# A change to a kernel

A Trainium2 kernel in raw Bass. Each change is traced through the code before it is run; then its result is given, and at the end why.

## The inputs

The reference program's inputs, by name, type and shape:

~~~text
x: float32 [12500, 64]
src: int32 [212500]
dst: int32 [212500]
edge_attr_16: float32 [212500, 16]
L0_gnn_enc_W: float32 [64, 64]
L0_gnn_enc_b: float32 [64]
L0_gnn_msg_W1: float32 [3, 144, 64]
L0_gnn_msg_b1: float32 [3, 64]
L0_gnn_msg_W2: float32 [3, 64, 64]
L0_gnn_msg_b2: float32 [3, 64]
L0_gnn_gru_Wih: float32 [3, 64, 192]
L0_gnn_gru_Whh: float32 [3, 64, 192]
L0_gnn_gru_bih: float32 [3, 192]
L0_gnn_gru_bhh: float32 [3, 192]
L0_gnn_ro_W1: float32 [64, 64]
L0_gnn_ro_b1: float32 [64]
L0_gnn_ro_W2: float32 [64, 64]
L0_gnn_ro_b2: float32 [64]
~~~

## The kernel

This version passes the check below. Parts that the changes do not touch are left out, as marked.

~~~python
import concourse.bass as bass
from concourse import mybir
from contextlib import ExitStack
F32 = mybir.dt.float32
BF16 = mybir.dt.bfloat16
I32 = mybir.dt.int32
U32 = mybir.dt.uint32
ALU = mybir.AluOpType
ACT = mybir.ActivationFunctionType
AX = mybir.AxisListType
LAYERS = 3
HID = 64
EDGE_DIM = 16
NODES = 12500
EDGES = 212500
EDGE_TILES = 8
STEP = EDGE_TILES * 128
STEPS = -(-EDGES // STEP)
WINDOW = 96
KEDGE = WINDOW + 1 + EDGE_DIM
GROUP = 4
GROUPS = STEPS // GROUP
BLOCKS = 2
RUN = EDGE_TILES // BLOCKS
PAIR = 2 * HID
HOT = WINDOW + 2
LOADS = 16 * (1 + GROUP)
REACH = 48
AHEAD = 22
ROWS = BLOCKS * REACH
LOOP_STEPS = 8
LOOPS = STEPS // LOOP_STEPS
CHUNK = 468
CPART = CHUNK // 4
CHUNKS = -(-NODES // CHUNK)
LOOPED = CHUNKS - 1
HALF = LOOP_STEPS // 2
NPAD = CHUNKS * CHUNK
NWIN = NPAD + WINDOW
MAX_PASSES = NODES // WINDOW + 1
LAST_NODES = NODES - (CHUNKS - 1) * CHUNK
LAST_PARTS = -(-LAST_NODES // 8) * 2
NLAST = (CHUNKS - 1) * CHUNK + LAST_PARTS * 4
END_PARTS = 96
END = NLAST - 2 * END_PARTS
SPANS = [(c * CHUNK, CHUNK // 4, 4) for c in range(CHUNKS - 1)] + [((CHUNKS - 1) * CHUNK, (END - (CHUNKS - 1) * CHUNK) // 4, 4), (END, END_PARTS, 2)]
FAST_CHUNKS = len(SPANS)
END_STAGES = [[(FAST_CHUNKS - 1, j) for j in range(LOOP_STEPS)],
              [(FAST_CHUNKS - 1, 0), (FAST_CHUNKS - 2, 5), (FAST_CHUNKS - 1, 1), (FAST_CHUNKS - 1, 2), (FAST_CHUNKS - 2, 6),
               (FAST_CHUNKS - 1, 3), (FAST_CHUNKS - 1, 4), (FAST_CHUNKS - 2, 7), (FAST_CHUNKS - 1, 5), (FAST_CHUNKS - 1, 6), (FAST_CHUNKS - 1, 7)]]
GATHER_SLOTS = LOOP_STEPS
LAST_EDGES = EDGES - (STEPS - 1) * STEP
LAST_TILES = -(-LAST_EDGES // 128)
LAST_ROWS = LAST_EDGES - (LAST_TILES - 1) * 128
assert STEPS == GROUP * GROUPS and LAST_TILES == RUN + 1
SHORT = 16 * (EDGE_TILES - LAST_TILES)
CREDIT = GATHER_SLOTS
ROW_SLOTS = 4
PAIRS = CHUNKS // 2
X_PIECES = [(0, 1), (1, 4), (4, 9), (9, 14)]
ENC_PAIRS = PAIRS + 1
RANGES_AFTER = 10
WEIGHTS = 16
ONES = 6
assert CHUNKS == 2 * PAIRS + 1 and LOOPED == LOOPS
GRU_OPS = 6
NORM_OPS = 9
EPS = 1e-5
def build(nc, io):
    with ExitStack() as ctx:
        def sb(name, shape, dt=F32):
            return ctx.enter_context(nc.sbuf_tensor(name, shape, dt))
        def sem(name):
            return ctx.enter_context(nc.semaphore(name))
        p_tab = [nc.dram_tensor(f"p_tab{l}", [NPAD, HID], F32).ap() for l in range(LAYERS)]
        q_tab = [nc.dram_tensor(f"q_tab{l}", [NWIN, HID], F32).ap() for l in range(LAYERS)]
        rel_tab = nc.dram_tensor("rel_tab", [BLOCKS, STEPS * 128], F32).ap()
# ... lines 78 to 130 left out
        apart = sb("apart", [128, 1])
        state = sb("state", [128, NWIN])
        sums = sb("sums", [128, NWIN + 4])
        x_halves = sums[:, 0:ENC_PAIRS * CHUNK]
        idx_all = sb("idx_all", [128, STEPS, EDGE_TILES], U32)
        idx = [sb(f"idx{h}", [128, HALF, EDGE_TILES], U32) for h in range(2)]
# ... lines 137 to 159 left out
        folds = sb("folds", [128, BLOCKS, PAIR])
        counts_all = sb("counts", [128, 2 * CHUNK], BF16)
        counts = [counts_all[:, s * GROUP * BLOCKS * 34:(s + 1) * GROUP * BLOCKS * 34].rearrange("p (b c) -> p b c", c=34) for s in range(2)]
        chunk = counts_all[:].bitcast(F32)[:, 0:CHUNK]
        chunk_sum = sb("chunk_sum", [128, CHUNK])
        zr = sb("zr", [128, CHUNK])
        n_hi = sb("n_hi", [128, CHUNK])
        zdiff = sb("zdiff", [128, CHUNK])
        h_next = sb("h_next", [128, CHUNK])
        spots = zdiff[0:STEPS // 2, 0:2 * STEPS].rearrange("p (k s) -> p k s", k=2)
        units = h_next[:, 0:128]
        rn, npre, diff = n_hi[0:HID, :], zdiff[0:HID, :], h_next[0:HID, :]
        stage = sb("stage", [CPART, 2, 4, HID])
        enc_stage = [p_src_all[0:CPART, 4 + 2 * s:6 + 2 * s].rearrange("p a g f -> p (a g f)").rearrange(
            "p (h t j f) -> p h t j f", h=2, t=2, j=4) for s in range(2)]
        hid = sb("hid", [HID + 1, CHUNK])
        x_rows = sb("x_rows", [CPART, 4, HID])
        y = sb("y", [CPART, 4, HID])
# ... lines 178 to 186 left out
        bank = [ctx.enter_context(nc.psum_tensor(f"bank{i}", [128, 512], F32)) for i in range(5)]
# ... lines 188 to 190 left out
        work_ps = ctx.enter_context(nc.psum_tensor("work_ps", [128, 3 * EDGE_TILES * HID], F32))
# ... lines 192 to 199 left out
        spots_ps = sum_ps[:, 256:256 + HOT]
        row_ps = sum_ps[:, 256 + HOT:257 + HOT]
        count_ps = sum_ps[0:34, 128:128 + WINDOW]
        consts = sem("consts")
        dst_in = sem("dst_in")
        steps_in = sem("steps_in")
        weights_in = sem("weights_in")
        extremes = sem("extremes")
        reduced = sem("reduced")
        ranges_ps = sem("ranges_ps")
        setup = sem("setup")
        vw_ps = sem("vw_ps")
        vw_sb = sem("vw_sb")
        zero_rows = sem("zero_rows")
        zeroed = sem("zeroed")
        cleared = sem("cleared")
        sums_clear = sem("sums_clear")
        state_in = sem("state_in")
        bias_ready = sem("bias_ready")
        enc_bias_ps = sem("enc_bias_ps")
        enc_bias = sem("enc_bias")
        idx_all_in = sem("idx_all_in")
        first_in = sem("first_in")
        first_done = sem("first_done")
        rel_stored = sem("rel_stored")
        apart_done = sem("apart_done")
        prepared = sem("prepared")
        edges_in = [sem(f"edges_in{s}") for s in range(2)]
        rows_in = [sem(f"rows_in{s}") for s in range(2)]
        ahead_in = [sem(f"ahead_in{s}") for s in range(2)]
        windows_clear = sem("windows_clear")
        shifted = sem("shifted")
        ranged = sem("ranged")
        bias_rows = sem("bias_rows")
        hot_t_made = sem("hot_t_made")
        mixed = sem("mixed")
        with_edge = sem("with_edge")
# ... lines 237 to 268 left out
        enc_ps = sem("enc_ps")
        enc_h = sem("enc_h")
        gates_ps = sem("gates_ps")
        zr_ready = sem("zr_ready")
# ... lines 273 to 284 left out
        def done(k):
            return k + (CREDIT + 1)
        def slot_free(k, slots=2):
            return k + (CREDIT + 1 - slots)
        def single_free(k):
            return k + CREDIT
        def arrivals(k, s, each, slots=2):
            return (k - s) * (each // slots) + each
        def cols(c):
            return bass.ds(c * CHUNK, CHUNK)
        def before(l, c):
            return c + l * CHUNKS
        def stored_before(l, c):
            return 32 * (c + CHUNKS * l + ENC_PAIRS // 2)
        def all_stored(eng, l, chunks=CHUNKS):
            eng.wait_ge(stored[0], 32 * (chunks * l + ENC_PAIRS // 2))
            if l == 0:
                eng.wait_ge(stored[1], 32 * (ENC_PAIRS // 2))
        def enc_rows(table, i):
            rows = table.rearrange("(c p j) f -> p c (j f)", p=CPART, j=4)
            return rows[:, i::ENC_PAIRS]
        def settle(eng):
            eng.sem_inc(pace, 1)
        def load_flags(eng):
            eng.wait_ge(windows, 1)
            return (eng.value_load(flags[0:1, 0:1], min_val=1, max_val=MAX_PASSES),
                    eng.value_load(flags[0:1, 1:2], min_val=0, max_val=STEPS + MAX_PASSES))
        def run_slow(eng, l, passes, lead=None, front=None, back=None, trail=None, chunk_begin=None,
                     chunk_stage=None, end_pass=None, end_passes=None):
            k0 = 0 if l == 0 else passes * (l * STEPS)
            last = k0 + passes * STEPS - 1
            def part(what, i, k, g, j):
                if what:
                    n = i * LOOP_STEPS + j
                    what(l, n, k + n, (g[0] + n, g[1]), j % GATHER_SLOTS)
            def round_of_steps(i, k, g, first=False, final=False):
                for j in range(LOOP_STEPS):
                    if j + 2 < LOOP_STEPS or not final:
                        part(lead, i, k, g, j + 2)
                    if j + 1 < LOOP_STEPS or not final:
                        part(front, i, k, g, j + 1)
                    if j or not first:
                        part(trail, i, k, g, j - 1)
                    part(back, i, k, g, j)
            with eng.Fori(0, passes) as w:
                k = k0 + w * STEPS
                part(lead, 0, k, (0, 0), 0)
                part(lead, 0, k, (0, 0), 1)
                part(front, 0, k, (0, 0), 0)
                round_of_steps(0, k, (0, 0), first=True)
                with eng.Fori(1, LOOPS - 1) as i:
                    round_of_steps(i, k, (0, 0))
                round_of_steps(LOOPS - 1, k, (0, 0), final=True)
                part(trail, LOOPS - 1, k, (0, 0), LOOP_STEPS - 1)
                if end_pass:
                    end_pass(l, w, k + (STEPS - 1))
            if end_passes:
                end_passes(l)
            if chunk_stage:
                with eng.Fori(0, LOOPED) as c:
                    chunk_begin(l, c)
                    for j in range(LOOP_STEPS):
                        chunk_stage(l, j, c, last)
                chunk_begin(l, LOOPED)
                for j in range(LOOP_STEPS):
                    chunk_stage(l, j, LOOPED, last)
        def chunk_stages(m):
            i, j = m // LOOP_STEPS, m % LOOP_STEPS
            if i == 0:
                return []
            if i < LOOPS - 1:
                return [(i - 1, j)]
            if j < HALF:
                return [(i - 1, 2 * j), (i - 1, 2 * j + 1)]
            return ([(i, 0), (i, 1), (i, 2)], [(i, 3), (i, 4), (i, 5)], [(i, 6), (i, 7), (i + 1, 0), (i + 1, 1), (i + 1, 2)],
                    [(i + 1, 3), (i + 1, 4)])[j - HALF]
        def last_of(l, c):
            return l * STEPS + (8 * c + 7 if c < LOOPS - 1 else STEPS - HALF - 1 if c == LOOPS - 1 else
                                STEPS - HALF if c == LOOPS else STEPS - 1)
        def nth(l, c):
            return c + l * FAST_CHUNKS
        def wide(c):
            return SPANS[c][1] * SPANS[c][2]
        def span_rows(table, c):
            at, p, each = SPANS[c]
            return table[at:at + p * each].rearrange("(p j) f -> p j f", j=each)
        def nodes_of(c):
            return slice(SPANS[c][0], SPANS[c][0] + wide(c))
        def results_of(c):
            return (bank[0] if c == LOOPS else n_ps)[0:SPANS[c][1], 0:SPANS[c][2] * HID]
        def group_bases(eng, kind, g):
            return nc.values_load_multi_w_load_instructions(
                base_i[0:1, GROUP * g:GROUP * (g + 1)], engines=(kind,), min_val=0, max_val=NODES,
                skip_runtime_bounds_check_because="base_i is a destination, at most NODES")[1]
        def parts(c):
            return LAST_PARTS if isinstance(c, int) and c == CHUNKS - 1 else CPART
        def chunk_rows(table, c, n=CPART):
            rows = table.rearrange("(c p j) f -> c p j f", p=CPART, j=4)
            return rows[bass.ds(c, 1), 0:n].rearrange("o p j f -> (o p) j f")
        enc_ps_of = [(sum_ps, zr_ps), (n_ps, pq_ps)]
        def pq_view(ps, n=CPART):
            return ps[0:n, :].rearrange("p (j t f) -> p j t f", j=4, t=2)
        block = ctx.enter_context(nc.Block())
        @block.sync
        def _(sp):
            sp.dma_start(enc_wt[HID:128], io["enc_wt"]).then_inc(enc_in, 16)
            sp.dma_start(w1_nodes[HID:128], io["w1_nodes"]).then_inc(enc_in, 16)
            for q in range(len(X_PIECES)):
                piece = slice(X_PIECES[q][0] * CHUNK, X_PIECES[q][1] * CHUNK)
                sp.dma_start(x_halves[:, piece], io["x_halves"][:, piece]).then_inc(x_in[q], 16)
            sp.dma_start(dst_steps, io["dst_steps"]).then_inc(steps_in, 16)
# ... lines 396 to 398 left out
            for i in range(ENC_PAIRS):
                halves = 2 if i + ENC_PAIRS < CHUNKS else 1
                sp.wait_ge(enc_staged, i + 1)
                settle(sp)
                for t, table in enumerate((p_tab[0], q_tab[0][0:NPAD, :])):
                    sp.dma_start(enc_rows(table, i), enc_stage[i % 2][:, 0:halves, t].rearrange("p h j f -> p h (j f)")).then_inc(stored[i % 2], 16)
            sp.wait_ge(first_done, 1)
# ... lines 406 to 408 left out
            sp.wait_ge(zeroed, 1)
            sp.dma_start(q_tab[0][NPAD:NWIN, :], zeros[0:WINDOW, 0:HID]).then_inc(zero_rows, 16)
            for l in range(1, LAYERS):
                sp.dma_start(q_tab[l][NLAST:NWIN, :].rearrange("(p j) f -> p j f", j=2),
                             zeros[0:(NWIN - NLAST) // 2, 0:2 * HID].rearrange("p (j f) -> p j f", j=2)).then_inc(zero_rows, 16)
            passes, slow = load_flags(sp)
            def lead(l, m, k, g, s):
                if s % HALF == 0:
                    h = s // HALF
                    sp.wait_ge(added, done(k) - (HALF + 1))
                    settle(sp)
                    sp.dma_start(idx[h][:], io["src"][:, bass.ds(m, HALF), :]).then_inc(idx_in[h], 16)
            def front(l, m, k, g, s):
                s = s % 2
                if isinstance(m, int) and m == 0:
                    all_stored(sp, l)
                sp.wait_ge(combined, slot_free(k))
                settle(sp)
                sp.dma_start(pick[s][WINDOW + 1:KEDGE, :].rearrange("f (t p) -> f t p", p=128),
                             io["edge_s"][bass.ds(m, 1)].rearrange("o (t f) p -> f (o t) p", f=EDGE_DIM)).then_inc(edge_in[s], 16)
                base = sp.value_load(base_i[0:1, bass.ds(m, 1)], min_val=0, max_val=NODES)
                sp.dma_start(source[0:WINDOW, l, s, :], q_tab[l][bass.ds(base, WINDOW), :]).then_inc(edge_in[s], 16)
            def end_pass(l, w, k):
                sp.sem_inc(pass_read, 1)
                sp.wait_ge(windows, (passes + 1) * l + w + 2)
                settle(sp)
            def end_passes(l):
                sp.wait_ge(windows, (passes + 1) * (l + 1) + 1)
                settle(sp)
            def chunk_begin(l, c):
                pass
            def chunk_stage(l, j, c, last):
                if l == LAYERS - 1 and j == 2:
                    sp.wait_ge(norm, c * NORM_OPS + 1)
                    settle(sp)
                    sp.dma_start(x_rows[0:parts(c)], chunk_rows(io["x_pad"], c, parts(c))).then_inc(xr_in, 16)
            sp.wait_ge(cleared, ONES)
            sp.wait_ge(zero_rows, 16 * LAYERS)
            sp.wait_ge(rel_stored, 16 * BLOCKS)
            def group_inputs(n, g):
                if n >= 2:
                    sp.wait_ge(mixed, GROUP * (n - 1))
                sp.dma_start(attrs[n % 2], io["edge_k"][g].rearrange("q (s p) -> q s p", p=128)).then_inc(edges_in[n % 2], 16)
                wide = GROUP * 128
                for b in range(BLOCKS):
                    sp.dma_start(hot_rows[n % 2][REACH * b:REACH * (b + 1), :],
                                 rel_tab[b:b + 1, wide * g:wide * (g + 1)].to_broadcast([REACH, wide])).then_inc(rows_in[n % 2], 16)
            def group_windows(l, n, g):
                bases = group_bases(sp, mybir.EngineType.SP, g)
                for j in range(GROUP):
                    here = q_tab[l][bass.ds(bases[j], REACH), :]
                    pairs = bass.AP(here.tensor, here.offset, [[HID, REACH], [1, PAIR]])
                    sp.dma_start(windows_of[GROUP * (n % 2) + j][0:REACH, 0:PAIR], pairs).then_inc(edges_in[n % 2], 16)
            def shift_counts(c):
                sp.wait_ge(kept, last_of(0, c) + 1)
                first = max(SPANS[c][0], 1)
                end = nodes_of(c).stop
                sp.dma_start(state[34:35, first:end], state[33:34, first - 1:end - 1]).then_inc(shifted, 16)
            def fast_rows(c):
                if c:
                    sp.wait_ge(norm, (c - 1) * NORM_OPS + 1)
                sp.dma_start(x_rows[0:SPANS[c][1], 0:SPANS[c][2]], span_rows(io["x_pad"], c)).then_inc(xr_in, 16)
            with sp.If(slow == 0):
                sp.wait_ge(windows_clear, 1)
                for l in range(LAYERS):
                    n0 = GROUPS * l
                    for g in range(2):
                        group_inputs(n0 + g, g)
                    if l == 1:
                        shift_counts(FAST_CHUNKS - 1)
                    all_stored(sp, l, FAST_CHUNKS)
                    for g in range(2):
                        group_windows(l, n0 + g, g)
                    for g in range(2, GROUPS):
                        group_inputs(n0 + g, g)
                        group_windows(l, n0 + g, g)
                        if l == LAYERS - 1 and g % 2:
                            fast_rows(g // 2 - 1)
                        if l == 0 and g % 2:
                            shift_counts(g // 2 - 1)
                    if l == 0:
                        shift_counts(LOOPED - 1)
                        shift_counts(LOOPED)
                for c in range(GROUPS // 2 - 1, FAST_CHUNKS):
                    fast_rows(c)
            with sp.Else():
                for l in range(LAYERS):
                    run_slow(sp, l, passes, lead, front, None, None, chunk_begin, chunk_stage, end_pass, end_passes)
        @block.gpsimd
        def _(pool):
            nc.gpsimd.memset(ident[:], 1.0).then_inc(consts, 1)
            nc.gpsimd.iota(iota_i[:], pattern=[[1, HOT]], base=-1, channel_multiplier=0)
            nc.gpsimd.iota(row_i[:], pattern=[[0, 1]], base=0, channel_multiplier=1)
            final = (LOOPS - 1) * LOOP_STEPS
            nc.gpsimd.iota(stair_i[:, 0:final], pattern=[[CHUNK, LOOPS - 1], [0, LOOP_STEPS]], base=0, channel_multiplier=0)
            for first, end, node in ((final, final + HALF, (LOOPS - 1) * CHUNK), (final + HALF, final + HALF + 1, LOOPS * CHUNK),
                                     (final + HALF + 1, STEPS, END)):
                nc.gpsimd.iota(stair_i[:, first:end], pattern=[[0, end - first]], base=node, channel_multiplier=0)
            nc.gpsimd.iota(rungs_i[:], pattern=[[WINDOW, MAX_PASSES]], base=0, channel_multiplier=0)
# ... lines 508 to 529 left out
            for n, rows in enumerate(ones):
                if n:
                    pool.wait_ge(cleared, n)
                nc.gpsimd.memset(rows, 1.0).then_inc(cleared, 1)
            nc.gpsimd.memset(state[0:HID, :], 0.0).then_inc(cleared, 1)
            passes, slow = load_flags(pool)
            def lead(l, m, k, g, s):
                h = s // HALF
                if s % HALF == 0:
                    pool.wait_ge(idx_in[h], arrivals(k, s, 16, LOOP_STEPS))
                pool.wait_ge(added, slot_free(k, GATHER_SLOTS))
                settle(pool)
                short = isinstance(m, int) and m == STEPS - 1
                for t in range(LAST_TILES if short else EDGE_TILES):
                    rows = LAST_ROWS if short and t == LAST_TILES - 1 else 128
                    pool.indirect_dma_start(
                        out=p_src[s][0:rows, t, :], out_offset=None, in_=p_tab[l][0:NODES, :],
                        in_offset=bass.IndirectOffsetOnAxis(ap=idx[h][0:rows, s % HALF, t:t + 1], axis=0)).then_inc(gathered[s], 16)
            def end_pass(l, w, k):
                pool.wait_ge(added, done(k))
                settle(pool)
                each = 16 * EDGE_TILES * STEPS // GATHER_SLOTS
                pool.inc_swdge_sem(gathered, [each] * (GATHER_SLOTS - 1) + [each - SHORT], mode="sub")
                pool.sem_inc(pass_read, 1)
# ... lines 554 to 571 left out
        def _(pe):
# ... lines 573 to 611 left out
            def lead(l, m, k, g, s):
                s = s % 2
                pe.wait_ge(hot_t_ready, done(k))
                pe.wait_ge(pick_ready, single_free(k))
                for g in range(EDGE_TILES):
                    last = nc.tensor.transpose(hott_ps[0:WINDOW, g * 128:(g + 1) * 128], hot_t[s][:, g, :], ident[:])
                last.then_inc(flipped, 1)
            def front(l, m, k, g, s):
                s = s % 2
                pe.wait_ge(pick_ready, done(k))
                pe.wait_ge(edge_in[s], arrivals(k, s, 32))
                pe.wait_ge(added, slot_free(k))
                for g in range(EDGE_TILES):
                    last = nc.tensor.matmul(pre_ps[s][:, g, :], pick[s][0:KEDGE, g * 128:(g + 1) * 128],
                                            source[0:KEDGE, l, s, :], start=True, stop=True)
                last.then_inc(combined, 1)
            def back(l, m, k, g, s):
                s = s % 2
                pe.wait_ge(hot_ready, done(k))
                pe.wait_ge(msg_ready, done(k))
                pe.wait_ge(summed, single_free(k))
                for g in range(EDGE_TILES):
                    last = nc.tensor.matmul(sum_ps[0:HID + 1, 0:WINDOW], msg[s][:, g, :], hot[s][:, g, :],
                                            start=(g == 0), stop=(g == EDGE_TILES - 1))
                last.then_inc(scattered, 1)
            def chunk_begin(l, c):
                n, w = before(l, c), 4 * parts(c)
                pe.wait_ge(chunk_h_in, n + 1)
                if l == LAYERS - 1:
                    pe.wait_ge(hid_ready, c + 1)
                if l == 0:
                    settle(pe)
                    nc.tensor.matmul(n_ps[HID:128, 0:w], enc_w[HID:128, :], chunk[HID:128, 0:w],
                                     start=True, stop=True).then_inc(enc_ps, 1)
                    pe.wait_ge(enc_h, c + 1)
                for ps, g in ((zr_ps, 0), (n_ps, 2 * HID)):
                    nc.tensor.matmul(ps[:, 0:w], gate_w[HID:128, l, g:g + 128], chunk[HID:128, 0:w], start=True, stop=False)
            def chunk_stage(l, j, c, last):
                n, w = before(l, c), 4 * parts(c)
                if j == 0:
                    pe.wait_ge(chunk_in, n + 1)
# ... lines 653 to 655 left out
                if j == 3:
                    pe.wait_ge(gru, GRU_OPS * (n + 1) + 1)
                    if l < LAYERS - 1:
                        pe.wait_ge(staged, n + 1)
                        hn = h_next[:, 0:w].rearrange("q (p j) -> q j p", j=4)
                        for q in range(4):
                            end = nc.tensor.matmul(pq_ps[0:parts(c), q * 128:(q + 1) * 128], hn[HID:128, q, :],
                                                   w1_nodes[HID:128, l + 1, :], start=True, stop=True)
                        end.then_inc(projected, 1)
# ... lines 665 to 668 left out
                if j == 4 and l == LAYERS - 1:
# ... lines 670 to 672 left out
                    for q in range(4):
                        end = nc.tensor.matmul(pq_ps[0:parts(c), q * HID:(q + 1) * HID], hv[:, q, :], ro_w2b[:],
                                               start=True, stop=True)
                    end.then_inc(y_ps, 1)
            def mix(k):
                l, m, n, s = k // STEPS, k % STEPS, k // GROUP, k % GROUP
                if s == 0:
                    pe.wait_ge(edges_in[n % 2], LOADS * (n // 2 + 1))
                    pe.wait_ge(ahead_in[n % 2], 16 * GROUP * (n // 2 + 1))
                    pe.wait_ge(hot_t_made, n + 1)
                if m == 0:
                    pe.wait_ge(bias_rows, 48 * (l + 1))
                nc.tensor.matmul(edge_ps[k % 2], attrs[n % 2][:, s, :], w1_edges[:, l, :], start=True, stop=True)
                nc.tensor.matmul(node_ps[k % 2], hot_rows[n % 2][0:ROWS + 1, s * 128:(s + 1) * 128],
                                 windows_of[k % (2 * GROUP)][0:ROWS + 1, :], start=True, stop=True).then_inc(mixed, 1)
            def spread_step(k):
                l, n, s = k // STEPS, k // GROUP, k % GROUP
                pe.wait_ge(folded, k + 1)
                if l == 0:
                    for b in range(BLOCKS):
                        nc.tensor.matmul(count_ps, counts[n % 2][:, s * BLOCKS + b, :], hot_ones[n % 2][:, s * BLOCKS + b, 1:WINDOW + 1],
                                         start=(b == 0), stop=(b == BLOCKS - 1))
                for b in range(BLOCKS):
                    last = nc.tensor.matmul(fold_ps, folds[:, b, :], hot_all[n % 2][:, s * BLOCKS + b, 1:WINDOW + 1],
                                            start=(b == 0), stop=(b == BLOCKS - 1))
                last.then_inc(spread_out, 1)
            def early_gates(l, c):
                pe.wait_ge(staged, min(nth(l, c), (LAYERS - 1) * FAST_CHUNKS))
                if l == LAYERS - 1:
                    pe.wait_ge(hid_ready, c)
                for ps, g in ((zr_ps, 0), (n_ps, 2 * HID)):
                    nc.tensor.matmul(ps[:, 0:wide(c)], gate_w[:, l, g:g + 128], state[:, nodes_of(c)], start=True, stop=False)
            def late_gates(l, c):
                w = wide(c)
                if l == 0:
                    pe.wait_ge(staged, nth(l, c))
                    pe.wait_ge(enc_h, LOOPS + 1)
                pe.wait_ge(chunk_in, nth(l, c) + 1)
                for ps, g in ((zr_ps, 0), (n_ps, 2 * HID)):
                    end = nc.tensor.matmul(ps[:, 0:w], sum_w[:, l, g:g + 128], chunk_sum[:, 0:w], start=(l == 0), stop=(l > 0))
                if l == 0:
                    pe.wait_ge(shifted, 16 * (c + 1))
                    for ps, g in ((zr_ps, 0), (n_ps, 2 * HID)):
                        end = nc.tensor.matmul(ps[:, 0:w], gate_w[:, l, g:g + 128], state[:, nodes_of(c)], start=False, stop=True)
                end.then_inc(gates_ps, 1)
            def fast_chunk(l, c, j):
                n, w, here, (_, p, each) = nth(l, c), wide(c), nodes_of(c), SPANS[c]
                if j == 0:
                    if n:
                        pe.wait_ge(staged, min(n, (LAYERS - 1) * FAST_CHUNKS))
                    if l == LAYERS - 1 and c:
                        pe.wait_ge(norm, (c - 1) * NORM_OPS + 4)
                    if l == 0:
                        first, end = here.start, NLAST if c == LOOPS else here.stop
                        nc.tensor.matmul(n_ps[HID:128, 0:end - first], enc_w[HID:128, :], state[HID:128, first:end],
                                         start=True, stop=True).then_inc(enc_ps, 1)
                        pe.wait_ge(enc_h, c + 1)
                        pe.wait_ge(shifted, 16 * (c + 1))
                    pe.wait_ge(chunk_in, n + 1)
                    for ps, g in ((zr_ps, 0), (n_ps, 2 * HID)):
                        nc.tensor.matmul(ps[:, 0:w], gate_w[:, l, g:g + 128], state[:, here], start=True, stop=False)
                        end = nc.tensor.matmul(ps[:, 0:w], sum_w[:, l, g:g + 128], chunk_sum[:, 0:w], start=False, stop=True)
                    end.then_inc(gates_ps, 1)
                if j == 3:
                    pe.wait_ge(gru, GRU_OPS * (n + 1))
                    if l < LAYERS - 1:
                        hn = state[:, here].rearrange("q (p j) -> q j p", j=each)
                        for q in range(each):
                            end = nc.tensor.matmul(zr_ps[0:p, q * PAIR:(q + 1) * PAIR], hn[HID:128, q, :],
                                                   w1_nodes[HID:128, l + 1, :], start=True, stop=True)
                        end.then_inc(projected, 1)
                    else:
                        nc.tensor.matmul(zr_ps[0:HID, 0:w], ro_w1[HID:128, :], state[HID:128, here],
                                         start=True, stop=True).then_inc(hid_ps, 1)
                if j == 4 and l == LAYERS - 1:
                    pe.wait_ge(hid_ready, c + 1)
                    hv = hid[:, 0:w].rearrange("q (p j) -> q j p", j=each)
                    for q in range(each):
                        end = nc.tensor.matmul(results_of(c)[:, q * HID:(q + 1) * HID], hv[:, q, :], ro_w2b[:],
                                               start=True, stop=True)
                    end.then_inc(y_ps, 1)
            with pe.If(slow == 0):
                pe.wait_ge(state_in, 16)
                for l in range(LAYERS):
                    k0 = l * STEPS
                    mix(k0)
                    for m in range(STEPS):
                        if m:
                            spread_step(k0 + m - 1)
                        if m + 1 < STEPS:
                            mix(k0 + m + 1)
                        for c, j in chunk_stages(m):
                            fast_chunk(l, c, j)
                    if l:
                        early_gates(l, FAST_CHUNKS - 1)
                    spread_step(k0 + STEPS - 1)
                    late_gates(l, FAST_CHUNKS - 1)
                    for j in (3, 4):
                        fast_chunk(l, FAST_CHUNKS - 1, j)
            with pe.Else():
                pe.sem_inc(flipped, CREDIT)
# ... lines 774 to 780 left out
                        pe.wait_ge(staged, CHUNKS * l + 1)
                    run_slow(pe, l, passes, lead, front, back, None, chunk_begin, chunk_stage)
        @block.scalar
        def _(act):
            act.wait_ge(w1_ps, 1)
            act.wait_ge(zeroed, 2)
            for h in range(2):
                half = slice(h * HID, (h + 1) * HID)
                last = nc.scalar.copy(enc_w1[half, h, :], pq_ps[half, 0:2 * HID])
            last.then_inc(w1_sb, 1)
            for i in range(ENC_PAIRS):
                act.wait_ge(enc_projected, i + 1)
                if i >= 2:
                    act.wait_ge(stored[i % 2], 32 * (i // 2))
                for b, ps in enumerate(enc_ps_of[i % 2]):
                    last = nc.scalar.copy(enc_stage[i % 2][:, :, :, 2 * b:2 * b + 2, :].rearrange("p h t j f -> p j h t f"),
                                          ps[0:CPART, :].rearrange("p (j h t f) -> p j h t f", j=2, h=2, t=2))
                last.then_inc(enc_staged, 1)
            act.dma_start(state[HID:128, 0:NPAD], io["x_t"]).then_inc(state_in, 16)
            act.wait_ge(setup, 1)
            for l in range(LAYERS):
                act.wait_ge(vw_ps, l + 1)
                nc.scalar.copy(sum_w[:, l, 0:3 * HID], zr_ps[:, 0:3 * HID])
                nc.scalar.copy(gate_w[WINDOW - HID:HID, l, 0:3 * HID], n_ps[WINDOW - HID:HID, 0:3 * HID])
                nc.scalar.copy(count_w[HID:HID + 1, l, :], n_ps[HID:HID + 1, 0:3 * HID]).then_inc(vw_sb, 1)
            passes, slow = load_flags(act)
            act.wait_ge(cleared, ONES)
            act.wait_ge(bias_ready, 1)
            act.wait_ge(state_in, 16)
            def lead(l, m, k, g, s):
                s = s % 2
                act.wait_ge(flipped, done(k))
                act.wait_ge(combined, slot_free(k))
                nc.scalar.copy(pick[s][0:WINDOW, :], hott_ps[0:WINDOW, :]).then_inc(pick_ready, 1)
            def back(l, m, k, g, s):
                s = s % 2
                act.wait_ge(added, done(k))
                act.wait_ge(scattered, slot_free(k))
                nc.scalar.activation(msg[s][:, :, 0:HID], pre[s][:], ACT.Relu).then_inc(msg_ready, 1)
            def chunk_begin(l, c):
                n, w = before(l, c), 4 * parts(c)
                act.wait_ge(gru, n * GRU_OPS + 1)
                if l:
                    act.wait_ge(h_kept, CHUNKS * l + 1)
                settle(act)
                nc.scalar.copy(chunk[HID:128, 0:w], state[HID:128, bass.ds(c * CHUNK, w)]).then_inc(chunk_h_in, 1)
            def chunk_stage(l, j, c, last):
                n, w = before(l, c), 4 * parts(c)
                if j == 0:
                    act.wait_ge(summed, done(last))
                    settle(act)
                    nc.scalar.copy(chunk_sum[0:HID + 1, 0:w], sums[0:HID + 1, bass.ds(c * CHUNK, w)]).then_inc(chunk_in, 1)
                if j == 1:
                    act.wait_ge(gates_ps, n + 1)
# ... lines 835 to 838 left out
                if j == 3 and l < LAYERS - 1:
                    act.wait_ge(gru, GRU_OPS * (n + 1) + 1)
                    settle(act)
                    nc.scalar.copy(state[HID:128, bass.ds(c * CHUNK, w)], h_next[HID:128, 0:w]).then_inc(h_kept, 1)
                if j == 4 and l < LAYERS - 1:
                    act.wait_ge(projected, n + 2)
                    act.wait_ge(stored[0], stored_before(l, c))
                    nc.scalar.copy(stage[0:parts(c)].rearrange("p t j f -> p j t f"), pq_view(pq_ps, parts(c))).then_inc(staged, 1)
                    act.wait_ge(staged, n + 2)
                    act.dma_start(chunk_rows(p_tab[l + 1], c, parts(c)), stage[0:parts(c), 0]).then_inc(stored[0], 16)
                    act.dma_start(chunk_rows(q_tab[l + 1][0:NPAD, :], c, parts(c)), stage[0:parts(c), 1]).then_inc(stored[0], 16)
                if j == 4 and l == LAYERS - 1:
                    act.wait_ge(hid_ps, c + 2)
                    act.wait_ge(norm, c * NORM_OPS + 1)
                    nc.scalar.activation(hid[0:HID, 0:w], zr_ps[0:HID, 0:w], ACT.Relu, bias=ro_b1[:]).then_inc(hid_ready, 1)
                if j == 6 and l == LAYERS - 1:
                    act.wait_ge(norm, c * NORM_OPS + 8)
                    nc.scalar.activation(sd[0:parts(c)], veps[0:parts(c)], ACT.Sqrt).then_inc(sd_ready, 1)
                if j == 7 and l == LAYERS - 1:
                    act.wait_ge(norm, (c + 1) * NORM_OPS + 1)
                    if isinstance(c, int) and c == CHUNKS - 1:
                        whole = LAST_NODES // 64 * 16
                        rows = io["out"][c * CHUNK:NODES, :].rearrange("(p j) f -> p j f", j=4)
                        act.dma_start(rows[0:whole], y_out[0:whole]).then_inc(out_done, 16)
                        act.dma_start(rows[whole:], y_out[whole:LAST_NODES // 4]).then_inc(out_done, 16)
                    else:
                        act.dma_start(chunk_rows(io["out"][0:(CHUNKS - 1) * CHUNK, :], c), y_out[:]).then_inc(out_done, 16)
            def fast_chunk(l, c, j):
                n, w, (at, p, each) = nth(l, c), wide(c), SPANS[c]
# ... lines 868 to 901 left out
            def windows_ahead(l, n, g):
                bases = group_bases(act, mybir.EngineType.Activation, g)
                for j in range(GROUP):
                    here = q_tab[l][bass.ds(bases[j] + AHEAD, REACH), :]
                    pairs = bass.AP(here.tensor, here.offset, [[HID, REACH], [1, PAIR]])
                    act.dma_start(windows_of[GROUP * (n % 2) + j][REACH:ROWS, PAIR:2 * PAIR], pairs).then_inc(ahead_in[n % 2], 16)
            with act.If(slow == 0):
# ... lines 909 to 918 left out
                    for g in range(2):
                        windows_ahead(l, GROUPS * l + g, g)
                    for m in range(STEPS):
                        if m % GROUP == 0 and GROUP <= m < STEPS - GROUP:
                            g = m // GROUP + 1
                            act.wait_ge(mixed, GROUP * (GROUPS * l + g - 1))
                            windows_ahead(l, GROUPS * l + g, g)
                        for c, j in chunk_stages(m):
                            fast_chunk(l, c, j)
                    for c, j in END_STAGES[l == LAYERS - 1]:
                        fast_chunk(l, c, j)
                act.wait_ge(out_done, 16 * (FAST_CHUNKS + 1))
            with act.Else():
                for credit in (pick_ready, msg_ready):
                    act.sem_inc(credit, CREDIT)
                for credit in (staged, h_kept, hid_ready):
                    act.sem_inc(credit, 1)
                act.sem_inc(out_done, 16)
                act.wait_ge(vw_sb, LAYERS)
                nc.scalar.copy(sum_w[HID:HID + 1, :, 0:3 * HID], count_w[HID:HID + 1]).then_inc(vw_sb, 1)
                for l in range(LAYERS):
                    run_slow(act, l, passes, lead, None, back, None, chunk_begin, chunk_stage)
                act.wait_ge(out_done, 16 * (CHUNKS + 2))
        @block.vector
        def _(dve):
            nc.vector.memset(zeros[:], 0.0).then_inc(zeroed, 1)
            nc.vector.memset(gate_w[:], 0.0)
            nc.vector.memset(sum_w[:], 0.0).then_inc(setup, 1)
            nc.vector.memset(enc_w1[0:HID, 1, :], 0.0)
            nc.vector.memset(enc_w1[HID:128, 0, :], 0.0).then_inc(zeroed, 1)
            nc.vector.memset(enc_b_last[HID:128, :], 0.0).then_inc(enc_bias, 1)
            nc.vector.memset(units, 1.0)
            nc.vector.memset(sums[:, ENC_PAIRS * CHUNK:], 0.0).then_inc(sums_clear, 1)
            dve.wait_ge(consts, 2)
            dve.wait_ge(steps_in, 16)
            blocks = dst_steps.rearrange("p j (b e) -> p j b e", b=BLOCKS)
            nc.vector.tensor_reduce(block_low[:], blocks, AX.X, ALU.min)
            nc.vector.tensor_reduce(block_high[:], blocks, AX.X, ALU.max).then_inc(ranged, 1)
            nc.vector.memset(outside_n[:], 0.0)
# ... lines 958 to 999 left out
            def link(op):
                chain[0] += 1
                op.then_inc(setup, 1)
                dve.wait_ge(setup, chain[0])
# ... lines 1004 to 1031 left out
            for i in range(2):
                nc.vector.memset(sums[:, ENC_PAIRS // 2 * CHUNK * i:ENC_PAIRS // 2 * CHUNK * (i + 1)], 0.0).then_inc(sums_clear, 1)
            dve.wait_ge(enc_bias_ps, 1)
            for s in range(2):
# ... lines 1036 to 1040 left out
            def rel_of(m):
                return rel[:, bass.ds(m, 1), :].rearrange("p o g -> p (o g)").unsqueeze(2).to_broadcast([128, EDGE_TILES, WINDOW])
            node = iota_ps.unsqueeze(1).to_broadcast([128, EDGE_TILES, WINDOW])
            def lead(l, m, k, g, s):
                s = s % 2
                dve.wait_ge(flipped, slot_free(k))
                nc.vector.tensor_tensor(hot_t[s][:], rel_of(m), node, ALU.is_equal).then_inc(hot_t_ready, 1)
            def front(l, m, k, g, s):
                s = s % 2
                dve.wait_ge(scattered, slot_free(k))
                nc.vector.tensor_tensor(hot[s][:], rel_of(m), node, ALU.is_equal).then_inc(hot_ready, 1)
            def back(l, m, k, g, s):
                r, s = s, s % 2
                g, shorts = g
                if isinstance(m, int) and m == STEPS - 1:
                    shorts += 1
                landed = arrivals(g, r, 16 * EDGE_TILES, GATHER_SLOTS)
                dve.wait_ge(gathered[r], landed - SHORT * shorts if r == GATHER_SLOTS - 1 else landed)
                dve.wait_ge(combined, done(k))
                dve.wait_ge(msg_ready, slot_free(k))
                nc.vector.tensor_tensor(pre[s][:], pre_ps[s][:], p_src[r][:], ALU.add).then_inc(added, 1)
            def trail(l, m, k, g, s):
                base = dve.value_load(base_i[0:1, bass.ds(m, 1)], min_val=0, max_val=NODES)
                dve.wait_ge(scattered, done(k))
                dve.wait_ge(summed, single_free(k))
                here = bass.ds(base, WINDOW)
                nc.vector.tensor_tensor(sums[0:HID + 1, here], sum_ps[0:HID + 1, 0:WINDOW], sums[0:HID + 1, here],
                                        ALU.add).then_inc(summed, 1)
            def end_pass(l, w, k):
                dve.wait_ge(hot_ready, done(k))
                dve.wait_ge(pass_read, (passes * l + w + 1) * 2)
                nc.vector.tensor_scalar(rel[:], rel[:], float(-WINDOW), None, ALU.add)
                nc.vector.tensor_scalar(start_f[:], start_f[:], float(WINDOW), None, ALU.add).then_inc(window_step, 1)
                dve.wait_ge(window_step, (passes + 1) * l + w + 1)
                nc.vector.tensor_scalar(base_i[:], start_f[:], float(NODES), None, ALU.min).then_inc(windows, 1)
                dve.wait_ge(windows, (passes + 1) * l + w + 2)
                settle(dve)
            def end_passes(l):
                nc.vector.tensor_tensor(rel[:], dst_i[:], base_all[:].unsqueeze(2).to_broadcast([128, STEPS, EDGE_TILES]), ALU.subtract)
                nc.vector.tensor_copy(start_f[:], base_f).then_inc(window_step, 1)
                nc.vector.tensor_scalar(base_i[:], base_f, float(NODES), None, ALU.min).then_inc(windows, 1)
                dve.wait_ge(windows, (passes + 1) * (l + 1) + 1)
                settle(dve)
            def chunk_begin(l, c):
                w = 4 * parts(c)
                if l == 0:
                    dve.wait_ge(enc_ps, c + 1)
                    nc.vector.tensor_scalar(chunk[HID:128, 0:w], n_ps[HID:128, 0:w], enc_b[HID:128, :], None,
                                            ALU.add).then_inc(enc_h, 1)
            def chunk_stage(l, j, c, last):
                n, w = before(l, c), 4 * parts(c)
                g0 = GRU_OPS * n + 1
                if j == 1:
                    dve.wait_ge(chunk_in, n + 1)
                    dve.wait_ge(summed, done(last))
                    nc.vector.tensor_copy(sums[0:HID + 1, bass.ds(c * CHUNK, w)], zeros[0:HID + 1, 0:w]).then_inc(gru, 1)
                    dve.wait_ge(zr_ready, n + 1)
                    nc.vector.scalar_tensor_tensor(rn[:, 0:w], n_ps[HID:128, 0:w], bias_hn[HID:128, l:l + 1], zr[HID:128, 0:w],
# ... lines 1099 to 1137 left out
            def make_hot(n):
                g = n % GROUPS
                first = rel_first[:, GROUP * g:GROUP * (g + 1), :].rearrange("p s b -> p (s b)").unsqueeze(2).to_broadcast([128, GROUP * BLOCKS, HOT])
                nc.vector.tensor_tensor(hot_all[n % 2][:], first, spots_ps.unsqueeze(1).to_broadcast([128, GROUP * BLOCKS, HOT]), ALU.is_equal)
                if n < GROUPS:
                    runs = masks[:, GROUP * BLOCKS * g:GROUP * BLOCKS * (g + 1)].rearrange("p b j g -> p (b j) g")
                    nc.vector.tensor_reduce(run_counts[:], runs, AX.X, ALU.add).then_inc(counted, 1)
                    dve.wait_ge(counted, n + 1)
                    nc.vector.tensor_copy(counts[n % 2][:, :, 32:34], run_counts[:].rearrange("p (b j) -> p b j", j=2))
            def make_hot_t(n):
                rows = hot_rows[n % 2][0:ROWS, :]
                dve.wait_ge(rows_in[n % 2], 32 * (n // 2 + 1))
                nc.vector.tensor_tensor(rows, rows, row_ps[0:ROWS, :].to_broadcast([ROWS, GROUP * 128]), ALU.is_equal).then_inc(hot_t_made, 1)
            def landed(k):
                m, l = k % STEPS, k // STEPS
                full = l * (STEPS // ROW_SLOTS) + m // ROW_SLOTS + 1
                short = l + (m == STEPS - 1) if m % ROW_SLOTS == (STEPS - 1) % ROW_SLOTS else 0
                return 16 * (EDGE_TILES * full - (EDGE_TILES - LAST_TILES) * short)
            def edge_sums(k):
                m, r = k % STEPS, k % ROW_SLOTS
                rows = p_src[r].rearrange("p t f -> p (t f)")
                dve.wait_ge(gathered[r], landed(k))
                dve.wait_ge(mixed, k + 1)
                nc.vector.tensor_tensor(rows, edge_ps[k % 2], rows, ALU.add).then_inc(with_edge, 1)
                five = [128, BLOCKS, 2, RUN, HID]
                dve.wait_ge(with_edge, k + 1)
                nc.vector.tensor_tensor(
                    both_ps[k % 2].rearrange("p (f b j g) -> p b j g f", b=BLOCKS, j=2, g=RUN),
                    rows.rearrange("p (b g f) -> p b g f", b=BLOCKS, g=RUN).unsqueeze(2).to_broadcast(five),
                    node_ps[k % 2].rearrange("p (b j f) -> p b j f", b=BLOCKS, j=2).unsqueeze(3).to_broadcast(five), ALU.add).then_inc(joined, 1)
            def drop_masked(k):
                m = k % STEPS
                dve.wait_ge(joined, k + 1)
                runs = both_ps[k % 2].rearrange("p (f e) -> p f e", f=HID)
                edge_masks = masks[:, BLOCKS * m:BLOCKS * (m + 1)].rearrange("p b j g -> p (b j g)").unsqueeze(1).to_broadcast([128, HID, 2 * EDGE_TILES])
                nc.vector.scalar_tensor_tensor(runs, runs, 0.0, edge_masks, ALU.max, ALU.mult).then_inc(masked, 1)
            def fold(k):
                dve.wait_ge(masked, k + 1)
                nc.vector.tensor_reduce(folds[:].rearrange("p b (j f) -> p (b j) f", j=2), both_ps[k % 2].rearrange("p (f e g) -> p e f g", g=RUN, f=HID),
                                        AX.X, ALU.add).then_inc(folded, 1)
            def keep(k, base):
                dve.wait_ge(spread_out, k + 1)
                if k < STEPS:
                    here = bass.ds(base, WINDOW)
                    nc.vector.tensor_tensor(state[32:34, here], count_ps[32:34, :], state[32:34, here], ALU.add)
                here = bass.ds(base + 1, WINDOW)
                nc.vector.tensor_tensor(sums[:, here], fold_ps, sums[:, here], ALU.add).then_inc(kept, 1)
            def fast_chunk(l, c, j):
                n, w, here, (at, p, each) = nth(l, c), wide(c), nodes_of(c), SPANS[c]
                g0 = GRU_OPS * n
                if j == 0 and l == 0 and c <= LOOPS:
                    end = NLAST if c == LOOPS else at + w
                    dve.wait_ge(enc_ps, c + 1)
                    nc.vector.tensor_scalar(state[HID:128, at:end], n_ps[HID:128, 0:end - at], enc_b[HID:128, :], None,
                                            ALU.add).then_inc(enc_h, 1)
                if j == 1:
                    dve.wait_ge(chunk_in, n + 1)
# ... lines 1195 to 1200 left out
                if j == 2:
                    dve.wait_ge(n_ready, n + 1)
                    nc.vector.tensor_tensor(n_ps[0:HID, 0:w], state[HID:128, here], n_ps[HID:128, 0:w], ALU.subtract).then_inc(gru, 1)
                    dve.wait_ge(gru, g0 + 4)
                    nc.vector.tensor_tensor(zdiff[HID:128, 0:w], zr[0:HID, 0:w], n_ps[0:HID, 0:w], ALU.mult).then_inc(gru, 1)
                    dve.wait_ge(gru, g0 + 5)
                    nc.vector.tensor_tensor(state[HID:128, here], n_ps[HID:128, 0:w], zdiff[HID:128, 0:w], ALU.add).then_inc(gru, 1)
                if j == 5 and l == LAYERS - 1:
                    n0 = c * NORM_OPS
# ... lines 1210 to 1285 left out
def kernel(**inputs):
# ... lines 1287 to 1291 left out
    def pad(v, n, fill=0):
        out = np.full((n,) + v.shape[1:], fill, v.dtype)
        out[:len(v)] = v
        return out
# ... lines 1296 to 1301 left out
    def gates(v):
        return v.reshape(v.shape[:-1] + (3, HID))[..., [1, 0, 2], :].reshape(v.shape)
# ... lines 1304 to 1338 left out
    io = {}
    for name, v in arrays.items():
# ... lines 1341 to 1344 left out
        io[name] = nc.dram_tensor(f"in_{name}", v.shape, dt, kind="ExternalInput").ap()
    io["out"] = nc.dram_tensor("out", (NODES, HID), F32, kind="ExternalOutput").ap()
# ... lines 1347 to 1350 left out
~~~

## The check

Each version is built for the chip and then run in the instruction-level simulator with its race detector on. The run must end, and the outputs must be finite and agree with the reference within bounds. A version can fail by a data race, a semaphore race, a deadlock, NaN or inf, wrong values, a read of memory that it has not written, or a refusal by the build. The simulator fills memory that was never written with NaN and refuses most reads of bytes that still belong to an earlier tile.

## Change 1, to the kernel above

~~~diff
--- before.py
+++ after.py
@@ -215,6 +215,7 @@
         cleared = sem("cleared")
         sums_clear = sem("sums_clear")
         state_in = sem("state_in")
+        nodes_in = [sem(f"nodes_in{s}") for s in range(2)]
         bias_ready = sem("bias_ready")
         enc_bias_ps = sem("enc_bias_ps")
         enc_bias = sem("enc_bias")
@@ -464,6 +465,11 @@
                 first = max(SPANS[c][0], 1)
                 end = nodes_of(c).stop
                 sp.dma_start(state[34:35, first:end], state[33:34, first - 1:end - 1]).then_inc(shifted, 16)
+            def chunk_nodes(c):
+                if c >= 2:
+                    sp.wait_ge(enc_h, c - 1)
+                here = slice(c * CHUNK, c * CHUNK + 4 * parts(c))
+                sp.dma_start(state[HID:128, here], io["x_t"][:, here]).then_inc(nodes_in[c % 2], 16)
             def fast_rows(c):
                 if c:
                     sp.wait_ge(norm, (c - 1) * NORM_OPS + 1)
@@ -479,6 +485,8 @@
                     all_stored(sp, l, FAST_CHUNKS)
                     for g in range(2):
                         group_windows(l, n0 + g, g)
+                        if l == 0:
+                            chunk_nodes(g)
                     for g in range(2, GROUPS):
                         group_inputs(n0 + g, g)
                         group_windows(l, n0 + g, g)
@@ -486,6 +494,7 @@
                             fast_rows(g // 2 - 1)
                         if l == 0 and g % 2:
                             shift_counts(g // 2 - 1)
+                            chunk_nodes(g // 2 + 1)
                     if l == 0:
                         shift_counts(LOOPED - 1)
                         shift_counts(LOOPED)
@@ -724,6 +733,7 @@
                         pe.wait_ge(norm, (c - 1) * NORM_OPS + 4)
                     if l == 0:
                         first, end = here.start, NLAST if c == LOOPS else here.stop
+                        pe.wait_ge(nodes_in[c % 2], 16 * (c // 2 + 1))
                         nc.tensor.matmul(n_ps[HID:128, 0:end - first], enc_w[HID:128, :], state[HID:128, first:end],
                                          start=True, stop=True).then_inc(enc_ps, 1)
                         pe.wait_ge(enc_h, c + 1)
@@ -752,7 +762,6 @@
                                                start=True, stop=True)
                     end.then_inc(y_ps, 1)
             with pe.If(slow == 0):
-                pe.wait_ge(state_in, 16)
                 for l in range(LAYERS):
                     k0 = l * STEPS
                     mix(k0)
@@ -796,7 +805,6 @@
                     last = nc.scalar.copy(enc_stage[i % 2][:, :, :, 2 * b:2 * b + 2, :].rearrange("p h t j f -> p j h t f"),
                                           ps[0:CPART, :].rearrange("p (j h t f) -> p j h t f", j=2, h=2, t=2))
                 last.then_inc(enc_staged, 1)
-            act.dma_start(state[HID:128, 0:NPAD], io["x_t"]).then_inc(state_in, 16)
             act.wait_ge(setup, 1)
             for l in range(LAYERS):
                 act.wait_ge(vw_ps, l + 1)
@@ -806,7 +814,6 @@
             passes, slow = load_flags(act)
             act.wait_ge(cleared, ONES)
             act.wait_ge(bias_ready, 1)
-            act.wait_ge(state_in, 16)
             def lead(l, m, k, g, s):
                 s = s % 2
                 act.wait_ge(flipped, done(k))
@@ -934,8 +941,10 @@
                 for credit in (staged, h_kept, hid_ready):
                     act.sem_inc(credit, 1)
                 act.sem_inc(out_done, 16)
+                act.dma_start(state[HID:128, 0:NPAD], io["x_t"]).then_inc(state_in, 16)
                 act.wait_ge(vw_sb, LAYERS)
                 nc.scalar.copy(sum_w[HID:HID + 1, :, 0:3 * HID], count_w[HID:HID + 1]).then_inc(vw_sb, 1)
+                act.wait_ge(state_in, 16)
                 for l in range(LAYERS):
                     run_slow(act, l, passes, lead, None, back, None, chunk_begin, chunk_stage)
                 act.wait_ge(out_done, 16 * (CHUNKS + 2))
~~~

### Trace

1. The hunks, in order.
- Two semaphores, `nodes_in0` and `nodes_in1`, are added.
- SP gains `chunk_nodes(c)`: a wait on `enc_h`, then a DMA from `io["x_t"]` into `state[HID:128, here]`, incrementing `nodes_in[c % 2]` by 16.
- SP calls it in layer 0 for g = 0, 1, after each `group_windows`.
- SP calls `chunk_nodes(g // 2 + 1)` after `shift_counts(g // 2 - 1)` for odd g from 3.
- PE `fast_chunk`, layer 0, j == 0, gains a wait on `nodes_in[c % 2]`.
- PE loses `state_in` at the head of its fast branch.
- ACT loses the early whole load of `state[HID:128, 0:NPAD]`.
- ACT loses its `state_in` wait before the branch.
- ACT's Else gains the whole load and the wait before `run_slow`.

2. Constants. STEPS = ceil(212500/1024) = 208, GROUPS = 52, LOOPS = 26. CHUNKS = 27, NPAD = 12636. LAST_NODES = 12500 - 12168 = 332, LAST_PARTS = 84, NLAST = 12504, END = 12312. SPANS holds 26 full spans, then (12168, 36, 4) and (12312, 96, 2), so FAST_CHUNKS = 28.

3. Is every chunk loaded once? g = 0, 1 give c = 0, 1. Odd g = 3 gives 2, g = 27 gives 14, g = 51 gives 26. All of 0..26 appear once. For c = 26, `4 * parts(c)` is 4 * 84 = 336, so columns 12168..12504 are loaded. `parts` is the build-level function and c is a Python int, so the last-chunk case is taken.

4. Do the loads cover each encoder read? PE reads `state[HID:128, first:end]` with `end = NLAST if c == LOOPS`; c = 26 reads 12168..12504, exactly the loaded width. Chunk 27 has no j == 0 on PE: the largest c in `chunk_stages` is i + 1 = 26. Its columns 12312..12504 reach `late_gates`, after `pe.wait_ge(enc_h, LOOPS + 1)`, that is 27, and DVE wrote them in the c = 26 encoding. Columns 12504..12636 of the lower half now stay unwritten on the fast path. The printed readers go by `nodes_of`, whose last stop is 12504, or by the encoder span, so none touches them.

5. Semaphore thresholds. PE waits 16 * (c // 2 + 1): c = 0 and 1 wait 16, c = 2 waits 32, c = 26 waits 224. Even chunks 0..26 make 14 loads, 224; odd chunks 1..25 make 13, 208. Counts agree.

6. Can loads c and c + 2 be in flight together on one semaphore? The Trainium skill's page on DMA warns that two DMAs sharing a semaphore can let a wait pass on partial increments. Load c = 2 is issued after `sp.wait_ge(enc_h, c - 1)`, that is 1. That increment is on DVE's `tensor_scalar`, after `dve.wait_ge(enc_ps, 1)`, which is on PE's matmul after `nodes_in[0] >= 16`. So the first load has fully landed and its wait has passed before the second starts. For c = 14, SP needs enc_h 13, which chunk 12 gives; for c = 26 it needs 25, which chunk 24 gives. The semaphore question closes on that chain.

7. Does the new SP wait stop SP before work that PE needs to produce the increment? At g = 3 SP has issued inputs and windows for groups 0..3 and waited `kept` >= 8 in `shift_counts(0)`. It then needs enc_h 1. PE does chunk 0, j == 0 at m = 8, after `spread_step(7)` and `mix(9)`; step 9 is in group 2. Within that stage the encoder matmul precedes the `shifted` wait, and its `nodes_in[0]` load was issued at g = 0. DVE could build `make_hot_t` a group ahead, group 3, whose rows are issued too. Group 4 inputs themselves wait `mixed` >= 12, so nothing at m = 8 can depend on them.

8. A middle trip: g = 27 runs `shift_counts(12)`, waiting kept 104, then `chunk_nodes(14)`, waiting enc_h 13 from chunk 12 at m = 104. PE's `mix(105)` is group 26, already issued. Chunk 12 also waits `staged` 12; this needs chunk 11 to finish, with its shift issued at g = 25. No edge returns to a later SP instruction.

9. The last trip: g = 51 waits mixed 200, then `shift_counts(24)` waits kept 200, and `chunk_nodes(26)` waits enc_h 25. At m = 200 `chunk_stages` gives (24, 0) and (24, 1), and `mix(201)` uses group 50. Afterwards `shift_counts(25)` waits 204 and `shift_counts(26)` waits 205. Chunk 25 starts at m = 204, with its load issued at g = 49; chunk 26 starts at m = 206. No cycle appears.

10. Data races on `state`. The loads write partitions 64..127. Pool's memset covers `state[0:HID, :]`, `keep` writes 32..33, and the shift DMA touches 33..34; partitions are disjoint. DVE writes the same lower bytes in place, after `enc_ps`, hence after the load. Later hidden-state writes to a chunk come after its encoding. Chunk loads do not overlap in columns. No access remains unordered in the printed lines.

11. Did the removed PE wait order anything else? The old load was issued after ACT's encoder copies out of `sum_ps`, `zr_ps`, `n_ps` and `pq_ps`, so it may have hinted at an order. An issued DMA does not prove earlier ACT reads completed, though, and SP itself waits `enc_staged` up to 14 before its group inputs, while `mix` waits `edges_in` from those inputs. The order stands without `state_in`. The `sum_w` and `gate_w` copies came after the old load, so it never ordered them.

12. Did the removed ACT wait guard an ACT read of `state`? On the slow path `chunk_begin` copies `state[HID:128, ...]`; the Else waits `state_in` 16 first, after issuing the load there. The fast ACT stages are partly left out (868 to 901). The printed fast matmuls and DVE ops read the lower half only after `enc_h`. On the slow path PE and DVE reach node features through `chunk`, after ACT.

13. Legality. SP issues a plain fp32 HBM to SBUF copy, both sides [64, 468] or [64, 336], with partitions in dim 0 and element-aligned starts. `x_t` likely already had the matching [64, NPAD] shape, since its whole load had that destination. No SBUF space is added. Two more semaphores join the printed declarations and those in the omitted ranges; the Trainium skill gives 256, and the visible count is far below that.

14. Weighing. No fault was met. The riskiest new access is the reuse of `nodes_in[c % 2]` with a matmul reading freshly loaded `state`; `if c >= 2: sp.wait_ge(enc_h, c - 1)` closes it. Residual risk lies in the unseen fast ACT and setup lines. The forecast is a pass.

Verdict before the run: it passes the check (chance of passing: 88 in 100).

### Result

The version passed the check. It also gave the right result on a Trainium2 chip.

## Why change 1 passed

A near version deadlocked:

~~~text
DeadlockException: Deadlock detected!
simulate(): machine quiescent with 9 timeline(s) still parked — deadlock:
  Core 0: PE waits for ACT, ACT waits for PE.
  The program has branches, so an instruction said to be still to come may never run.
  Core 0: PE is stuck at I-25376 (EventSemaphore, just before kernel.py:694): state_in (Sem114) is 0 and must be >= 16. ACT I-40786 (DMACopy, kernel.py:944) would add 16, but comes 2098 instructions after I-33832, where ACT is stuck.
[cut]
~~~

From that version to this one:

~~~diff
--- before.py
+++ after.py
@@ -734,4 +734,5 @@
                     if l == 0:
                         first, end = here.start, NLAST if c == LOOPS else here.stop
+                        pe.wait_ge(nodes_in[c % 2], 16 * (c // 2 + 1))
                         nc.tensor.matmul(n_ps[HID:128, 0:end - first], enc_w[HID:128, :], state[HID:128, first:end],
                                          start=True, stop=True).then_inc(enc_ps, 1)
@@ -762,5 +763,4 @@
                     end.then_inc(y_ps, 1)
             with pe.If(slow == 0):
-                pe.wait_ge(state_in, 16)
                 for l in range(LAYERS):
                     k0 = l * STEPS
~~~

The change moves the whole `state_in` load into ACT's `act.Else()`, so on the fast path nothing raises `state_in`. Any wait on it left there can never be met. The near version kept `pe.wait_ge(state_in, 16)` at the head of `pe.If(slow == 0)`. Its message shows PE parked with `state_in` at 0, while the only increment still to come is an ACT `DMACopy` 2098 instructions after the place where ACT is stuck; that fits the copy now in the Else, likely never taken. ACT in turn waits for PE.

The passing version deletes that wait and puts `pe.wait_ge(nodes_in[c % 2], 16 * (c // 2 + 1))` directly before the encoder matmul. The deletion is what ends this deadlock. The new wait replaces the data ordering: without it the matmul could read columns whose load had not landed; removing it alone is not run.

Successive loads on one semaphore are kept apart by `sp.wait_ge(enc_h, c - 1)`: chunk c - 2's encoding follows its own `nodes_in` wait, so load c starts only after load c - 2 landed. The skill's DMA page gives the rule that only the full count means landed data; the deadlock rule comes from the code and the message.

The trace in hindsight. Steps 4 to 6 decided the data side: every encoder read is covered, and each count is ordered by `enc_h`. Steps 7 to 9 rightly found no cycle. Step 11 asked what else the deleted PE wait ordered, but never said that keeping it would hang, since `state_in` is now raised only in ACT's Else; that is the point the near run shows. One sentence of step 12 is false: not every printed fast read of the lower half comes after `enc_h`, since the encoder matmul reads `state[HID:128, first:end]` before it and is ordered by the new `nodes_in` wait, as step 6 has it. Step 12 leaves the fast ACT stages open because those lines are left out, and step 13 could not total the semaphores; the pass and the chip run settle both for this input.

To carry over. When a load and its increment move into one side of a branch, check every engine for waits on that semaphore on the other side, and check that a new wait orders each read that the old one guarded.
